# A change to a kernel

A Trainium2 kernel in raw Bass. Each change is traced through the code before it is run; then its result is given, and at the end why.

## The inputs

From the reference program:

~~~python
kernel_name = 'mk_flamingo_gated_d1_seqx_r2_88a314'
~~~

The reference program's inputs, by name, type and shape:

~~~text
x: float32 [4, 2048, 512]
ctx_1024: float32 [4, 128, 512]
g_xattn: float32 [1]
g_ffn: float32 [1]
L0_xattn_Wq: float32 [512, 512]
L0_xattn_bq: float32 [512]
L0_xattn_Wk: float32 [512, 512]
L0_xattn_bk: float32 [512]
L0_xattn_Wv: float32 [512, 512]
L0_xattn_bv: float32 [512]
L0_ffn_Wr: float32 [512, 8]
L0_ffn_br: float32 [8]
L0_ffn_W1: float32 [8, 512, 2048]
L0_ffn_b1: float32 [8, 2048]
L0_ffn_W2: float32 [8, 2048, 512]
L0_ffn_b2: float32 [8, 512]
~~~

## The kernel

This version passes the check below. Parts that the changes do not touch are left out, as marked.

~~~python
from contextlib import ExitStack
import concourse.bass as bass
from concourse import mybir
F32 = mybir.dt.float32
F32R = mybir.dt.float32r
U32 = mybir.dt.uint32
ALU = mybir.AluOpType
ACT = mybir.ActivationFunctionType
AX_X = mybir.AxisListType.X
P = 128
BATCH, SEQ, D = 4, 2048, 512
KEYS = 128
HIDDEN = 2048
EXPERTS = 8
KD = D // P
B32 = 32
NB = P // B32
ROWS = 512
TPB = ROWS // P
BLOCKS = BATCH * SEQ // ROWS
BPS = SEQ // ROWS
TILES = BLOCKS * TPB
TPS = SEQ // P
FC = HIDDEN // P
LEAD = BPS + 1
RING = 4
AHEAD = 3
EPS = 1e-5
NORM = float(D) ** -0.5
BIG = 3.0e38
K_NEWTON = 0.5 ** (1.0 / 3.0)
S_NEWTON = 3.0 * K_NEWTON * K_NEWTON
def gated_block(nc, x, ctx_in, g_xattn, g_ffn, wq, bq, wk, bk, wv, bv, wr, br, w1, b1, w2, b2, ident_in, rank_in, out):
    ctx = ExitStack()
    with ctx:
        def sb(name, shape, dt=F32):
            return ctx.enter_context(nc.sbuf_tensor(name, shape, dt))
        def sem(name):
            return ctx.enter_context(nc.semaphore(name))
        x2_dram = nc.dram_tensor("x2_dram", (TILES, P, D), F32, kind="Internal").ap()
        xn2T_dram = nc.dram_tensor("xn2T_dram", (TILES, P, D), F32, kind="Internal").ap()
        w_raw = sb("w_raw", [P, FC, 2 * D + 1])
        w_hi = sb("w_hi", [P, RING, 2 * D], F32R)
        w_lo = sb("w_lo", [P, RING, 2 * D], F32R)
        b1_cur = sb("b1_cur", [P, FC])
        b2_cur = sb("b2_cur", [P, D])
        xn2T_raw = sb("xn2T_raw", [P, TPB * NB, KD, B32])
        xn2T_hi = sb("xn2T_hi", [P, 2, KD, ROWS], F32R)
        xn2T_lo = sb("xn2T_lo", [P, 2, KD, ROWS], F32R)
        x2_blk = sb("x2_blk", [P, TPB, D])
        h_full = sb("h_full", [P, 2, ROWS])
        h_hi = sb("h_hi", [P, 2, ROWS], F32R)
# ... lines 53 to 61 left out
        gate_x = sb("gate_x", [P, 1])
        gate_f = sb("gate_f", [P, 1])
        eps_c = sb("eps_c", [P, 1])
        lnk_c = sb("lnk_c", [P, 1])
        bk_sb = sb("bk_sb", [P, KD])
        bq_sb = sb("bq_sb", [P, KD])
        x_ring = sb("x_ring", [P, 4, D])
        xn = sb("xn", [P, D])
        xnT = sb("xnT", [P, KD, P])
        neg_s = sb("neg_s", [P, KEYS])
        neg_max = sb("neg_max", [P, 1])
        probs = sb("probs", [P, KEYS])
        p_sum = sb("p_sum", [P, 1])
        p_inv = sb("p_inv", [P, 1])
        coef = sb("coef", [P, 1])
        pT = sb("pT", [P, P])
        xn2 = sb("xn2", [P, D])
        xn2T_st = sb("xn2T_st", [P, 2, NB, KD, B32])
        tile_sum = sb("tile_sum", [P, D])
        blk_sums = sb("blk_sums", [P, NB, KD, BPS])
        stats = [sb(f"stats{n}", [P, 6]) for n in (1, 2)]
        mean_var = sb("mean_var", [P, 2, 2])
# ... lines 84 to 93 left out
        def in_w(at, n):
            per = (2 * D + 1) * FC
            flat = w_raw[:].rearrange("p f n -> p (f n)")
            assert (at + 1) * KD * D <= per
            return flat[:, at * KD * D:at * KD * D + KD * n].rearrange("p (k n) -> p k n", k=KD)
        wk_sb, wq_sb, wv_sb, wqT = (in_w(i, D) for i in range(4))
        bqb, ctxT, kT = in_w(4, P), in_w(5, P), in_w(6, P)
        ctx_seq = in_w(7, P).rearrange("p k n -> p (k n)")
        bv_sb = x2_blk[:, 0, :]
        bank = [ctx.enter_context(nc.psum_tensor(f"bank{i}", [P, 512], F32)) for i in range(8)]
        out_bank = bank[0:4]
        h_bank = bank[4:6]
        BESIDE = dict(s=bank[6], pT=bank[6], o=bank[6], xnT=bank[7], router=bank[7])
        ALONE = dict(s=bank[6], pT=bank[5], o=bank[4], xnT=bank[7], router=bank[5])
        ident_in_sem, wq_in, wv_in, small_in = (sem(n) for n in ("ident_in", "wq_in", "wv_in", "small_in"))
        bk_in, bq_in, router_in = sem("bk_in"), sem("bq_in"), sem("router_in")
        wk_in = [sem(f"wk_in{half}") for half in range(2)]
        wqT_mm, wqT_act, wqT_dve, consts_done = (sem(n) for n in ("wqT_mm", "wqT_act", "wqT_dve", "consts_done"))
        ctx_loaded, ctxT_mm, ctxT_done = sem("ctx_loaded"), sem("ctxT_mm"), sem("ctxT_done")
        k_mm, k_done, m_mm, m_done = (sem(n) for n in ("k_mm", "k_done", "m_mm", "m_done"))
        v_mm, v_done, cb_mm, cb_done = (sem(n) for n in ("v_mm", "v_done", "cb_mm", "cb_done"))
        gates_done, warm_done = sem("gates_done"), sem("warm_done")
        x_loaded = [sem(f"x_loaded{i}") for i in range(4)]
        x2_stored = [sem(f"x2_stored{i}") for i in range(4)]
        xn2T_stored = [sem(f"xn2T_stored{i}") for i in range(2)]
        st_done = [sem(f"st_done{n}") for n in (1, 2)]
        mv_done, lnv_done, yk_done, ysq_done, newton_done, rstd_done = (
            sem(n) for n in ("mv_done", "lnv_done", "yk_done", "ysq_done", "newton_done", "rstd_done"))
        xn_done, xnT_mm, xnT_done = sem("xn_done"), sem("xnT_mm"), sem("xnT_done")
        s_mm, negs_done, s_read, p_done = (sem(n) for n in ("s_mm", "negs_done", "s_read", "p_done"))
        pT_mm, pT_done = sem("pT_mm"), sem("pT_done")
        pinv_done, coef_done, o_mm, x2_done = (sem(n) for n in ("pinv_done", "coef_done", "o_mm", "x2_done"))
        xn2_done, xn2T_done = sem("xn2_done"), sem("xn2T_done")
        tiles_summed = sem("tiles_summed")
        blk_done, seq_done, weighted_done, parts_done, router_mm, logits_done, top_done, reach_done, rank_done, expert_done = (
            sem(n) for n in ("blk_done", "seq_done", "weighted_done", "parts_done", "router_mm", "logits_done", "top_done", "reach_done", "rank_done", "expert_done"))
        w_loaded = [sem(f"w_loaded{f}") for f in range(FC)]
        b2_loaded = sem("b2_loaded")
        w_hi_done, w_lo_done, w_slot_free = sem("w_hi_done"), sem("w_lo_done"), sem("w_slot_free")
        xn2T_loaded, x2_loaded, out_stored = sem("xn2T_loaded"), sem("x2_loaded"), sem("out_stored")
        xhi_done, xlo_done = sem("xhi_done"), sem("xlo_done")
        h_mm, h_bank_free, h_hi_done, h_lo_done = (sem(n) for n in ("h_mm", "h_bank_free", "h_hi_done", "h_lo_done"))
        b2_added, out_mm, out_bank_free = sem("b2_added"), sem("out_mm"), sem("out_bank_free")
        def rows_of(w):
            return w.rearrange("(k p) n -> p k n", p=P)
        def loop(eng, lo, hi):
            return nc.Fori(lo, hi, engines=[eng.engine], hint_back_edge=True)
        def held(eng, v):
            return v if type(v) is int else eng.snap(eng.to_reg(v) if eng.engine == mybir.EngineType.SP else v)
        def wait(eng, s, v):
            if type(v) is not int or v > 0:
                eng.wait_ge(s, v)
        def sequence_of(eng, blk):
            return blk // BPS if type(blk) is int else nc.s_assert_within(eng.snap(blk >> 2), 0, BATCH - 1, skip_runtime_bounds_check_because="the loop ends at a fixed block")
        def parity(eng, blk):
            return at(blk % 2 if type(blk) is int else nc.s_assert_within(eng.snap(blk & 1), 0, 1, skip_runtime_bounds_check_because="the loop ends at a fixed block"), 1)
        def at(start, size):
            return slice(start, start + size) if type(start) is int else bass.ds(start, size)
        block = ctx.enter_context(nc.Block())
        @block.sync
        def _(sp):
            x2_blocks = x2_dram.rearrange("(s t) p n -> s p t n", t=TPB)
            xn2T_blocks = xn2T_dram.rearrange("(s t) (i r) (a kc) -> s a r (t i) kc", t=TPB, r=B32, a=NB)
            def load_x(m, q):
                sp.dma_start(x_ring[:, q, :], x[m, q]).then_inc(x_loaded[q], 16)
            def store_x2(m, q):
                n = held(sp, 4 * m + q + 1)
                wait(sp, x2_done, n)
                sp.dma_start(x2_dram[n - 1], x_ring[:, q, :]).then_inc(x2_stored[q], 16)
            def store_xn2T(m, q):
                n = held(sp, 4 * m + q + 1)
                wait(sp, xn2T_done, n)
                sp.dma_start(xn2T_dram[n - 1], xn2T_st[:, q % 2]).then_inc(xn2T_stored[q % 2], 16)
            def stores(m, q):
                first = type(m) is int and m == 0
                if q > 0:
                    store_x2(m, q - 1)
                elif not first:
                    store_x2(m - 1, 3)
                if q > 1:
                    store_xn2T(m, q - 2)
                elif not first:
                    store_xn2T(m - 1, q + 2)
            def load_ahead(m, q, last=False):
                if type(m) is int and m == 0 and q == 0:
                    load_x(m, 3)
                elif q == 0 or not last:
                    stored, normed = held(sp, 16 * (m + 1) if q else 16 * m), held(sp, 4 * m + q)
                    wait(sp, x2_stored[(q + 3) % 4], stored)
                    wait(sp, xn2_done, normed)
                    if q == 0:
                        load_x(m, 3)
                    else:
                        load_x(m + 1, q - 1)
            def load_ctx(b):
                wait(sp, ctxT_mm, held(sp, b))
                sp.dma_start(ctx_seq, ctx_in[b]).then_inc(ctx_loaded, 16)
            def load_chunks(e, f0, f1, used):
                for f in range(f0, f1):
                    if used is not None:
                        wait(sp, w_lo_done, held(sp, used + f + 1))
                    cols = slice(f * P, (f + 1) * P)
                    sp.dma_start(w_raw[:, f, 0:D].rearrange("p (k n) -> p k n", k=KD),
                                 w1[bass.ds(e, 1), :, cols].rearrange("e (k p) n -> p (e k) n", p=P)).then_inc(w_loaded[f], 16)
                    sp.dma_start(w_raw[:, f, D:2 * D], w2[bass.ds(e, 1), cols, :].rearrange("e p n -> p (e n)")).then_inc(w_loaded[f], 16)
                    with nc.allow_non_contiguous_dma(reason="one bias per partition"):
                        sp.dma_start(w_raw[:, f, 2 * D:2 * D + 1],
                                     b1[bass.ds(e, 1), cols].rearrange("e p -> p e")).then_inc(w_loaded[f], 16)
            def load_b2(e, used):
                if used is not None:
                    wait(sp, b2_added, held(sp, used))
                sp.dma_start(b2_cur[:], b2[bass.ds(e, 1), :].rearrange("e n -> (e n)").partition_broadcast(P)).then_inc(b2_loaded, 16)
            def chosen(m):
                wait(sp, expert_done, held(sp, m - (BPS - 1)))
                return sp.value_load(expert[0:1, m:m + 1], min_val=0, max_val=EXPERTS - 1)
            def load_xn2T(s):
                stored, split = held(sp, 32 * s + 32), held(sp, KD * s)
                for par in range(2):
                    wait(sp, xn2T_stored[par], stored)
                wait(sp, xhi_done, split)
                wait(sp, xlo_done, split)
                for a in range(NB):
                    sp.dma_start(xn2T_raw[a * B32:(a + 1) * B32].rearrange("p t k c -> p t (k c)"),
                                 xn2T_blocks[s, a]).then_inc(xn2T_loaded, 16)
            def store_out(s):
                wait(sp, out_bank_free, held(sp, 4 * s + 8))
                sp.dma_start(out[s], x2_blk[:]).then_inc(out_stored, 16)
            def load_x2(s):
                stored, free = held(sp, 16 * s + 16), held(sp, 16 * s)
                for q in range(TPB):
                    wait(sp, x2_stored[q], stored)
                wait(sp, out_stored, free)
                sp.dma_start(x2_blk[:], x2_blocks[s]).then_inc(x2_loaded, 16)
            def ffn_block(s, att=True, last_att=False, switch=False, closing=False):
                if att:
                    stores(s + LEAD, 0)
                if closing:
                    store_x2(BLOCKS - 1, 3)
                    store_xn2T(BLOCKS - 1, 2)
                if not (type(s) is int and s == 0):
                    store_out(s - 1)
                if type(s) is not int or s < BLOCKS - 1:
                    load_xn2T(s + 1)
                load_x2(s)
                if att:
                    load_ahead(s + LEAD, 0, last_att)
                    stores(s + LEAD, 1)
                if closing:
                    store_xn2T(BLOCKS - 1, 3)
                if switch:
                    e = chosen(s + LEAD)
                    load_chunks(e, 0, 4, FC * s)
                if att:
                    load_ahead(s + LEAD, 1, last_att)
                for q in range(2, TPB):
                    if att:
                        stores(s + LEAD, q)
                    if switch:
                        load_chunks(e, 4 * q - 4, 4 * q, FC * s)
                    if att:
                        load_ahead(s + LEAD, q, last_att)
                if switch:
                    load_chunks(e, 12, 16, FC * s)
                    load_b2(e, 4 * s + 4)
            sp.dma_start(ident[:], ident_in).then_inc(ident_in_sem, 16)
            load_ctx(0)
            for half in range(2):
                cols = slice(half * D // 2, (half + 1) * D // 2)
                sp.dma_start(wk_sb[:, :, cols], rows_of(wk)[:, :, cols]).then_inc(wk_in[half], 16)
            load_x(0, 0)
            with nc.allow_non_contiguous_dma(reason="small vectors, one value per partition"):
                sp.dma_start(bk_sb[:], bk.rearrange("(k p) -> p k", p=P)).then_inc(bk_in, 16)
                sp.dma_start(wq_sb, rows_of(wq)).then_inc(wq_in, 16)
                sp.dma_start(bq_sb[:], bq.rearrange("(k p) -> p k", p=P)).then_inc(bq_in, 16)
# ... lines 268 to 272 left out
            for i in range(NB):
                sp.dma_start(wr_sb[i * B32:(i + 1) * B32].rearrange("p k a e -> p (k a) e"),
                             wr.rearrange("(g r) e -> r g e", r=B32)).then_inc(router_in, 16)
            sp.dma_start(br_sb[:], br[None, :]).then_inc(router_in, 16)
            sp.dma_start(rank_down[:], rank_in).then_inc(router_in, 16)
            load_x(0, 2)
# ... lines 279 to 291 left out
            load_xn2T(0)
            load_ahead(LEAD - 1, 0)
            stores(LEAD - 1, 1)
            load_ahead(LEAD - 1, 1)
            e = chosen(LEAD - 1)
            load_chunks(e, 0, 3, None)
            stores(LEAD - 1, 2)
            load_ahead(LEAD - 1, 2)
            load_chunks(e, 3, 6, None)
            stores(LEAD - 1, 3)
            load_ahead(LEAD - 1, 3)
            load_chunks(e, 6, FC, None)
            load_b2(e, None)
            ffn_block(0)
            with loop(sp, 1, 3) as s:
                ffn_block(s)
            ffn_block(3, switch=True)
            with loop(sp, 4, 7) as s:
                ffn_block(s)
            ffn_block(7, switch=True)
            with loop(sp, 8, 10) as s:
                ffn_block(s)
            ffn_block(10, last_att=True)
            ffn_block(11, att=False, switch=True, closing=True)
            with loop(sp, 12, 15) as s:
                ffn_block(s, att=False)
            ffn_block(15, att=False)
            store_out(15)
            sp.wait_ge(out_stored, 16 * BLOCKS)
            for q in range(4):
                sp.wait_ge(x2_stored[q], 16 * BLOCKS)
            for par in range(2):
                sp.wait_ge(xn2T_stored[par], 32 * BLOCKS)
        @block.tensor
        def _(pe):
            def mm(dst, lhsT, rhs, start, stop):
                return pe.matmul(dst, lhsT, rhs, start=start, stop=stop)
            def transpose_xn(n, bk, q=0, m=0):
                wait(pe, xn_done, n)
                if bk is BESIDE and q == 3:
                    wait(pe, logits_done, held(pe, m - (BPS - 1)))
                for k in range(KD):
                    last = pe.transpose(bk["xnT"][:, k * P:(k + 1) * P], xn[:, k * P:(k + 1) * P], ident[:])
                last.then_inc(xnT_mm, 1)
            def scores(n, bk, b, q):
                wait(pe, xnT_done, n)
                if bk is BESIDE:
                    wait(pe, x2_done, held(pe, n - 1))
                if q == 0:
                    wait(pe, m_done, held(pe, b + 1))
                for k in range(KD):
                    last = mm(bk["s"][:, 0:KEYS], xnT[:, k, :], m_all[:, k, at(b * KEYS, KEYS)], k == 0, k == KD - 1)
                last.then_inc(s_mm, 1)
            def transpose_p(n, bk, q, m):
                wait(pe, p_done, n)
                if bk is ALONE and q == 2 and type(m) is int and m == LEAD - 1:
                    wait(pe, logits_done, 1)
                pe.transpose(bk["pT"][:, 0:P], probs[:], ident[:]).then_inc(pT_mm, 1)
            def attend(n, bk, b, q):
                wait(pe, pT_done, n)
                if bk is ALONE:
                    wait(pe, x2_done, held(pe, n - 1))
                if q == 0:
                    wait(pe, v_done, held(pe, b + 1))
                mm(bk["o"][:], pT[:], v_all[:, at(b, 1), :].rearrange("p o n -> p (o n)"), True, True).then_inc(o_mm, 1)
            def router(m, bk):
                turn = m - (BPS - 1)
                wait(pe, logits_done, turn - 1 if type(turn) is int else held(pe, turn - 1))
                wait(pe, parts_done, held(pe, turn))
                mm(bk["router"][0:1, 0:EXPERTS], ones[:], score_parts[:], True, True).then_inc(router_mm, 1)
            def slot_parts(m, q, bk):
                o_bk = BESIDE if type(m) is int and m == LEAD - 1 and q == TPB - 1 else bk
                n = held(pe, 4 * m + q + 1)
                b = sequence_of(pe, m)
                def part0():
                    transpose_xn(n, bk, q, m)
                def part1():
                    scores(n, bk, b, q)
                def part2():
                    transpose_p(n, bk, q, m)
                    if bk is BESIDE and q == 2:
                        router(m, bk)
                def part3():
                    attend(n, o_bk, b, q)
                return part0, part1, part2, part3
            def ctx_transpose(b):
                wait(pe, ctx_loaded, held(pe, 16 * b + 16))
                wait(pe, v_done, held(pe, b))
                for k in range(KD):
                    last = pe.transpose(bank[0][:, k * P:(k + 1) * P], ctx_seq[:, k * P:(k + 1) * P], ident[:])
                last.then_inc(ctxT_mm, 1)
            def keys_part(b, h0, h1):
                if h0 == 0:
                    wait(pe, ctxT_done, held(pe, b + 1))
# ... lines 386 to 391 left out
            def values_part(b, k0, k1):
                for k in range(k0, k1):
                    last = mm(bank[0][:], ctxT[:, k, :], wv_sb[:, k, :], k == 0, k == KD - 1)
                if k1 == KD:
                    last.then_inc(v_mm, 1)
# ... lines 397 to 405 left out
            def bias_scores(b):
                for h in range(KD):
                    last = mm(bank[1][:, 0:KEYS], bqb[:, h, :], kT[:, h, :], h == 0, h == KD - 1)
                last.then_inc(cb_mm, 1)
            def first_half(b):
                return ([lambda: ctx_transpose(b)] + [lambda h=h: keys_part(b, h, h + 1) for h in range(KD)]
                        + [lambda k=k: values_part(b, k, k + 1) for k in (0, 1)])
            def second_half(b):
                return ([lambda k=k: values_part(b, k, k + 1) for k in (2, 3)]
                        + [lambda d=d: folded_part(b, d, d + 1) for d in range(KD)] + [lambda: bias_scores(b)])
            def keep_clock():
                for _ in range(KD):
                    mm(bank[2][:, 0:P], ident[:], ident[:], True, True)
            def attention_block(m, fill):
                for q in range(TPB):
                    _, part1, part2, part3 = slot_parts(m, q, ALONE)
                    before_scores, after_scores, after_output = fill[q]
                    for piece in before_scores:
                        piece()
                    part1()
                    for piece in after_scores:
                        piece()
                    part2()
                    if not (type(m) is int and m == LEAD - 1 and q == TPB - 1):
                        transpose_xn(held(pe, 4 * m + q + 2), ALONE)
                    part3()
                    if q == 1 and type(m) is int and m == LEAD - 1:
                        router(m, ALONE)
                    for piece in after_output:
                        piece()
            def ffn_up(c, f, xs):
                wait(pe, w_lo_done, held(pe, c + 1))
                wait(pe, h_bank_free, held(pe, c + 1))
                dst, slot = h_bank[f % 2][:], f % RING
                for k in range(KD):
                    hi = w_hi[:, slot, k * P:(k + 1) * P]
                    lo = w_lo[:, slot, k * P:(k + 1) * P]
                    mm(dst, hi, xn2T_hi[:, xs, k, :].rearrange("p o n -> p (o n)"), k == 0, False)
                    mm(dst, hi, xn2T_lo[:, xs, k, :].rearrange("p o n -> p (o n)"), False, False)
                    last = mm(dst, lo, xn2T_hi[:, xs, k, :].rearrange("p o n -> p (o n)"), False, k == KD - 1)
                last.then_inc(h_mm, 1)
            def ffn_down(c, f):
                slot = f % RING
                whi, wlo = w_hi[:, slot, D:2 * D], w_lo[:, slot, D:2 * D]
                n = held(pe, c + 1)
                wait(pe, h_hi_done, n)
                for t in range(TPB):
                    if f == 0:
                        wait(pe, out_bank_free, held(pe, 4 * (c // FC) + t + 1 if type(c) is int else (c >> 2) + t + 1))
                    cols = slice(t * P, (t + 1) * P)
                    mm(out_bank[t][:], h_hi[:, f % 2, cols], whi, f == 0, False)
                    mm(out_bank[t][:], h_hi[:, f % 2, cols], wlo, False, False)
                wait(pe, h_lo_done, n)
                for t in range(TPB):
                    last = mm(out_bank[t][:], h_lo[:, f % 2, t * P:(t + 1) * P], whi, False, f == FC - 1)
                    if f == FC - 1 and t < TPB - 1:
                        last.then_inc(out_mm, 1)
                last.then_inc(w_slot_free, 1)
            def ffn_block(s, att=True, closing=False):
                xs = parity(pe, s)
                wait(pe, xlo_done, held(pe, KD * s + KD))
                for f in range(FC):
                    c = FC * s + f
                    if att and f % 4 == 0:
                        parts = slot_parts(s + LEAD, f // 4, BESIDE)
                    ffn_up(c, f, xs)
                    if f > 0:
                        ffn_down(c - 1, f - 1)
                    if att:
                        parts[f % 4]()
                    if closing and f == 9:
                        router(BLOCKS, BESIDE)
                ffn_down(FC * s + FC - 1, FC - 1)
            def warm_up(n):
                for _ in range(n):
                    mm(bank[7][:, 0:P], probs[:], probs[:], True, True)
            pe.wait_ge(warm_done, 1)
            warm_up(6)
            pe.wait_ge(ident_in_sem, 16)
# ... lines 485 to 499 left out
            folded_part(0, 0, KD)
            pe.wait_ge(router_in, 16 * (NB + 2))
            pe.wait_ge(consts_done, 4)
            bias_scores(0)
# ... lines 504 to 528 left out
        def _(act):
            A = nc.scalar.activation
            def ln_v_of(r):
                wait(act, mv_done, r)
                A(ln_v[:], mean_var[:, :, 1], ACT.Ln, bias=eps_c[:]).then_inc(lnv_done, 1)
            def inverse_roots(r):
                wait(act, lnv_done, r)
                A(y_k[:], ln_v[:], ACT.Exp, bias=lnk_c[:], scale=-0.5).then_inc(yk_done, 1)
                wait(act, yk_done, r)
                A(y_sq[:], y_k[:], ACT.Square).then_inc(ysq_done, 1)
            def exp_scores(n):
                wait(act, s_read, n)
                A(probs[:], neg_s[:], ACT.Exp, bias=neg_max[:], scale=-1.0, accum_out=p_sum[:]).then_inc(p_done, 1)
            def copy_pT(n, bk):
                wait(act, pT_mm, n)
                wait(act, o_mm, held(act, n - 1))
                A(pT[:], bk["pT"][:, 0:P], ACT.Copy).then_inc(pT_done, 1)
            def copy_xnT(n, bk):
                wait(act, xnT_mm, n)
                wait(act, s_mm, held(act, n - 1))
                A(xnT[:].rearrange("p k n -> p (k n)"), bk["xnT"][:], ACT.Copy).then_inc(xnT_done, 1)
            def slot_parts(m, q, bk):
                n = held(act, 4 * m + q + 1)
                def part0():
                    copy_xnT(n, bk)
                def part1():
                    r = held(act, n + 1)
                    ln_v_of(r)
                    if bk is BESIDE:
                        exp_scores(n)
                    inverse_roots(r)
                    if bk is ALONE:
                        exp_scores(n)
                def part2():
                    copy_pT(n, bk)
                return part0, part1, part2
            def copy_ctxT(b):
                wait(act, ctxT_mm, held(act, b + 1))
                A(ctxT.rearrange("p k n -> p (k n)"), bank[0][:], ACT.Copy).then_inc(ctxT_done, 1)
            def copy_folded(b):
                wait(act, m_mm, held(act, b + 1))
                A(m_all[:, :, at(b * KEYS, KEYS)], bank[2][:].rearrange("p (k n) -> p k n", k=KD), ACT.Copy).then_inc(m_done, 1)
            def copy_bias(b):
                wait(act, cb_mm, held(act, b + 1))
                A(cb_all[:, at(b * KEYS, KEYS)], bank[1][:, 0:KEYS], ACT.Copy).then_inc(cb_done, 1)
            def split_hi(c, f, b):
                wait(act, w_loaded[f], held(act, 48 * b + 48))
                wait(act, w_slot_free, held(act, c + 1))
                A(w_hi[:, f % RING, :], w_raw[:, f, 0:2 * D], ACT.Copy).then_inc(w_hi_done, 1)
            def split_xn2T(s, k):
                if k == 0:
                    wait(act, xn2T_loaded, held(act, 64 * s + 64))
                par = parity(act, s)
                A(xn2T_hi[:, par, k, :].rearrange("p o (t n) -> p (o t) n", n=B32), xn2T_raw[:, :, k, :], ACT.Copy).then_inc(xhi_done, 1)
            def hidden(c, f):
                n = held(act, c + 1)
                wait(act, h_mm, n)
                A(h_hi[:, f % 2, :], h_bank[f % 2][:], ACT.Relu, bias=b1_cur[:, f:f + 1], scale=-1.0).then_inc(h_hi_done, 1)
                A(h_full[:, f % 2, :], h_bank[f % 2][:], ACT.Relu, bias=b1_cur[:, f:f + 1], scale=-1.0).then_inc(h_bank_free, 1)
            def ffn_block(s, att=True, last=False, closing=False):
                b = sequence_of(act, s)
                b_next = None if last else sequence_of(act, s + 1)
                for f in range(FC):
                    c = FC * s + f
                    if att and f % 4 == 0:
                        parts = slot_parts(s + LEAD, f // 4, BESIDE)
                    hidden(c, f)
                    if att and f % 4 < 3:
                        parts[f % 4]()
                    if closing and f == 1:
                        ln_v_of(TILES + 2)
                        inverse_roots(TILES + 2)
                    if f + AHEAD < FC:
                        split_hi(c + AHEAD, f + AHEAD, b)
                    elif not last:
                        split_hi(c + AHEAD, f + AHEAD - FC, b_next)
                    if not last and f >= 8 and f % 2 == 0:
                        split_xn2T(s + 1, (f - 8) // 2)
            copy_ctxT(0)
            for h in (0, 2):
                act.wait_ge(wqT_mm, h + 1)
                A(wqT[:, h, :], bank[3 + h][:], ACT.Copy).then_inc(wqT_act, 1)
            act.wait_ge(small_in, 16 * 3)
            A(gates[:], gates[:], ACT.Tanh).then_inc(gates_done, 1)
# ... lines 613 to 617 left out
            copy_bias(0)
            def attention_block(m, ctxT_at=None, folded_at=None, last=False):
                for q in range(TPB):
                    part0, part1, part2 = slot_parts(m, q, ALONE)
                    part0()
                    if q == ctxT_at:
                        copy_ctxT(m + 1)
                    if last and q in (1, 2):
                        split_xn2T(0, 2 * q - 2)
                        split_xn2T(0, 2 * q - 1)
                    if last and q == 3:
                        split_hi(0, 0, 0)
                    part1()
                    part2()
                    if q == folded_at:
                        copy_folded(m)
                        copy_bias(m)
# ... lines 635 to 648 left out
        def _(dve):
            V = nc.vector
            def ln_stats(n, w, src):
                V.bn_stats(stats[w][:], src).then_inc(st_done[w], 1)
            def ln_aggregate(w, last):
                agg = V.bn_aggr(mean_var[:, w, :], stats[w][:])
                if last:
                    agg.then_inc(mv_done, 1)
# ... lines 657 to 664 left out
            def ln_apply(w, src, dst, done):
                V.tensor_scalar(dst, src, mean_var[:, w, 0:1], neg_rstd[:, w:w + 1], ALU.subtract, ALU.mult).then_inc(done, 1)
# ... lines 667 to 673 left out
            def slot_parts(m, q, bk, last_tile=False):
# ... lines 675 to 678 left out
                next_q, prev_q = (q + 1) % 4, (q + 3) % 4
                def part0():
                    if not last_tile:
                        wait(dve, x_loaded[next_q], held(dve, 16 * (m + 1) if q < 3 else 16 * (m + 2)))
                        ln_stats(held(dve, n + 1), 0, x_ring[:, next_q, :])
                    if bk is BESIDE and q == 2:
                        block_sum(m)
                        score_terms(m)
                    if not first:
                        output(held(dve, n - 1), prev_q, bk)
                    if bk is ALONE and q == 2 and type(m) is int and m == LEAD - 1:
                        choose_expert(m, bk)
                def part1():
                    if not first:
                        wait(dve, st_done[1], held(dve, n - 1))
                    if not last_tile:
                        wait(dve, st_done[0], held(dve, n + 1))
                    if q == 0:
                        wait(dve, cb_done, held(dve, b + 1))
                    wait(dve, p_done, held(dve, n - 1))
                    wait(dve, s_mm, n)
                    V.tensor_tensor(neg_s[:], bk["s"][:, 0:KEYS], cb_all[:, keys], ALU.subtract).then_inc(negs_done, 1)
                    if not first:
                        ln_aggregate(1, last_tile)
                    if not last_tile:
                        ln_aggregate(0, True)
                    wait(dve, negs_done, n)
                    V.tensor_reduce(neg_max[:], neg_s[:], AX_X, ALU.min).then_inc(s_read, 1)
                    if bk is ALONE and q == 1 and not (type(m) is int and m == 0):
                        block_sum(m)
                    if bk is ALONE and q == 1 and type(m) is int and m == LEAD - 1:
                        score_terms(m)
                def normed_x2():
                    if not first:
                        wait(dve, xn2T_done, held(dve, n - 2))
                        ln_apply(1, x_ring[:, prev_q, :], xn2[:], xn2_done)
                def part2():
                    ln_rstd(held(dve, n + 1))
                    if bk is BESIDE:
                        normed_x2()
                    if not last_tile:
                        wait(dve, xnT_mm, n)
                        ln_apply(0, x_ring[:, next_q, :], xn[:], xn_done)
                    if bk is ALONE:
                        normed_x2()
                    wait(dve, p_done, n)
                    V.reciprocal(p_inv[:], p_sum[:]).then_inc(pinv_done, 1)
                    wait(dve, pinv_done, n)
                    V.tensor_scalar(coef[:], p_inv[:], gate_x[:], NORM, ALU.mult, ALU.mult).then_inc(coef_done, 1)
                    if bk is BESIDE and q == 2:
                        choose_expert(m, bk)
                def part3():
                    if not first:
                        if q > 0:
                            transpose_xn2(held(dve, n - 1), q - 1, m)
                        else:
                            transpose_xn2(held(dve, n - 1), 3, m - 1)
                return part0, part1, part2, part3
            def add_bk(b):
                wait(dve, k_mm, held(dve, b + 1))
                V.tensor_tensor(kT, bank[1][:].rearrange("p (k n) -> p k n", k=KD),
                                bk_sb[:].rearrange("p (k o) -> p k o", o=1).to_broadcast([P, KD, P]), ALU.add).then_inc(k_done, 1)
            def add_bv(b):
                wait(dve, v_mm, held(dve, b + 1))
                V.tensor_tensor(v_all[:, at(b, 1), :].rearrange("p o n -> p (o n)"), bank[0][:], bv_sb, ALU.add).then_inc(v_done, 1)
            def attention_block(m, bk_after=None, bv_after=None):
                for q in range(TPB):
                    for part in slot_parts(m, q, ALONE):
                        part()
                    if q == bv_after:
                        add_bv(m)
                    if q == bk_after:
                        add_bk(m + 1)
            def transpose_xn2(n, q, m):
                wait(dve, xn2T_stored[q % 2], held(dve, 32 * m + 16 * (q // 2)))
                wait(dve, tiles_summed, held(dve, 3 * m + (-1, 0, 1, 1)[q]))
                wait(dve, xn2_done, n)
                V.transpose(xn2T_st[:, q % 2].bitcast(U32), xn2[:].rearrange("p (k a c) -> p a k c", k=KD, a=NB).bitcast(U32)).then_inc(xn2T_done, 1)
            def block_sum(m):
                in_seq = (m - 1) % BPS if type(m) is int else nc.s_assert_within(dve.snap((m + (BPS - 1)) & (BPS - 1)), 0, BPS - 1, skip_runtime_bounds_check_because="the loop ends at a fixed block")
                wait(dve, tiles_summed, held(dve, 3 * m))
                V.reduce_sum(blk_sums[:, :, :, at(in_seq, 1)].rearrange("p a k o -> p (a k) o"),
                             tile_sum[:].rearrange("p (g c) -> p g c", c=B32), AX_X).then_inc(blk_done, 1)
            def score_terms(m):
                mv = held(dve, m - (BPS - 1))
# ... lines 764 to 771 left out
            def choose_expert(m, bk):
                mv = held(dve, m - (BPS - 1))
                wait(dve, router_mm, mv)
                V.scalar_tensor_tensor(out=logits[:], in0=bk["router"][0:1, 0:EXPERTS], scalar=-1.0 / SEQ, in1=br_sb[:],
                                       op0=ALU.mult, op1=ALU.add).then_inc(logits_done, 1)
                wait(dve, logits_done, mv)
                V.reduce_max(top[:], logits[:], AX_X).then_inc(top_done, 1)
                wait(dve, top_done, mv)
# ... lines 780 to 785 left out
            def hidden_lo(c, f):
                wait(dve, h_bank_free, held(dve, c + 3))
                V.tensor_tensor(h_lo[:, f % 2, :], h_full[:, f % 2, :], h_hi[:, f % 2, :].bitcast(F32),
                                ALU.subtract).then_inc(h_lo_done, 1)
# ... lines 790 to 795 left out
            def add_b2(s, t):
                if t == 0:
                    wait(dve, x2_loaded, held(dve, 16 * s + 16))
                    wait(dve, b2_loaded, held(dve, 16 * (s // BPS + 1) if type(s) is int else 16 * ((s >> 2) + 1)))
                V.scalar_tensor_tensor(out=x2_blk[:, t, :], in0=b2_cur[:], scalar=gate_f[:], in1=x2_blk[:, t, :],
                                       op0=ALU.mult, op1=ALU.add).then_inc(b2_added, 1)
            def finish(s, t):
                if t < TPB - 1:
                    wait(dve, out_mm, held(dve, (TPB - 1) * s + t + 1))
                else:
                    wait(dve, w_slot_free, held(dve, RING + FC * s + FC))
                V.scalar_tensor_tensor(out=x2_blk[:, t, :], in0=out_bank[t][:], scalar=gate_f[:], in1=x2_blk[:, t, :],
                                       op0=ALU.mult, op1=ALU.add).then_inc(out_bank_free, 1)
            def ffn_block(s, att=True, last_att=False, last=False, closing=False):
                for f in range(FC):
                    c = FC * s + f
                    if att and f % 4 == 0:
                        parts = slot_parts(s + LEAD, f // 4, BESIDE, last_att and f == 12)
                    hidden_lo(c, f)
                    if att:
                        parts[f % 4]()
                    if closing and f == 0:
                        output(TILES, 3, BESIDE)
                    if closing and f == 1:
                        wait(dve, st_done[1], TILES)
                        ln_aggregate(1, True)
                    if closing and f == 3:
                        wait(dve, xn2T_done, TILES - 1)
                        ln_rstd(TILES + 2)
                        ln_apply(1, x_ring[:, 3, :], xn2[:], xn2_done)
                        transpose_xn2(TILES, 3, BLOCKS - 1)
                    if closing and f == 8:
                        block_sum(BLOCKS)
                        score_terms(BLOCKS)
                    if closing and f == 9:
                        choose_expert(BLOCKS, BESIDE)
                    if not last and f >= 8 and f % 2 == 0:
                        split_xn2T(s + 1, (f - 8) // 2)
                    if f >= 8 and f % 2 == 1:
                        add_b2(s, (f - 9) // 2)
                wait(dve, b2_added, held(dve, TPB * s + TPB))
                for t in range(TPB):
                    finish(s, t)
# ... lines 839 to 851 left out
            for h in (1, 3):
                dve.wait_ge(wqT_mm, h + 1)
                V.tensor_copy(wqT[:, h, :], bank[3 + h][:]).then_inc(wqT_dve, 1)
            dve.wait_ge(bq_in, 16)
            V.tensor_copy(bqb, bq_sb[:].rearrange("p (k o) -> p k o", o=1).to_broadcast([P, KD, P])).then_inc(consts_done, 1)
# ... lines 857 to 860 left out
            V.tensor_copy(gate_f[:], gates[:, 1:2]).then_inc(consts_done, 1)
            dve.wait_ge(router_in, 16 * (NB + 2))
            add_bv(0)
            dve.wait_ge(consts_done, 5)
# ... lines 865 to 877 left out
        def _(pool):
            def add_tile(m, q):
                total, stage = tile_sum[:], xn2T_st[:].rearrange("p o a k c -> p o (a k c)")
                if q == 1 and not (type(m) is int and m == 0):
                    wait(pool, blk_done, held(pool, m))
                if q > 1:
                    wait(pool, tiles_summed, held(pool, 3 * m + q - 1))
                wait(pool, xn2T_done, held(pool, 4 * m + q + 1))
                nc.gpsimd.tensor_tensor(total, stage[:, 0] if q == 1 else total, stage[:, q % 2], ALU.add).then_inc(tiles_summed, 1)
            for q in range(1, TPB):
                add_tile(0, q)
            with loop(pool, 1, LEAD - 1) as m:
                for q in range(1, TPB):
                    add_tile(m, q)
            for k in range(KD):
                pool.wait_ge(xhi_done, k + 1)
                nc.gpsimd.tensor_tensor(xn2T_lo[:, 0, k, :].rearrange("p (t n) -> p t n", n=B32), xn2T_raw[:, :, k, :],
                                        xn2T_hi[:, 0, k, :].rearrange("p (t n) -> p t n", n=B32).bitcast(F32),
                                        ALU.subtract).then_inc(xlo_done, 1)
            add_tile(LEAD - 1, 1)
            def ffn_block(s, end_before=True, begin=True):
                for f in range(FC):
                    wait(pool, w_hi_done, held(pool, FC * s + f + 1))
                    nc.gpsimd.tensor_tensor(w_lo[:, f % RING, :], w_raw[:, f, 0:2 * D],
                                            w_hi[:, f % RING, :].bitcast(F32), ALU.subtract)
                    nc.gpsimd.tensor_copy(b1_cur[:, f:f + 1], w_raw[:, f, 2 * D:2 * D + 1]).then_inc(w_lo_done, 1)
                    if end_before and f in (2, 5):
                        add_tile(s + LEAD - 1, 2 if f == 2 else 3)
                    if begin and f == 14:
                        add_tile(s + LEAD, 1)
            with loop(pool, 0, BLOCKS - LEAD) as s:
                ffn_block(s)
            ffn_block(BLOCKS - LEAD, begin=False)
            with loop(pool, BLOCKS - LEAD + 1, BLOCKS) as s:
                ffn_block(s, end_before=False, begin=False)
LN_K = -0.23104906018664842
_INS = ["x", "ctx_1024", "g_xattn", "g_ffn", "L0_xattn_Wq", "L0_xattn_bq", "L0_xattn_Wk", "L0_xattn_bk",
        "L0_xattn_Wv", "L0_xattn_bv", "L0_ffn_Wr", "L0_ffn_br", "L0_ffn_W1", "L0_ffn_b1", "L0_ffn_W2", "L0_ffn_b2"]
def kernel(**inputs):
# ... lines 917 to 921 left out
    for name in _INS:
# ... lines 923 to 926 left out
        args.append(nc.dram_tensor(f"in_{name}", a.shape, mybir.dt.from_np(a.dtype), kind="ExternalInput").ap())
    arrays["identity"] = np.eye(P, dtype=np.float32)
    args.append(nc.dram_tensor("identity", (P, P), F32, kind="ExternalInput").ap())
    arrays["rank_down"] = np.arange(EXPERTS, 0, -1, dtype=np.float32)[None, :]
    args.append(nc.dram_tensor("rank_down", (1, EXPERTS), F32, kind="ExternalInput").ap())
    out = nc.dram_tensor("out", (BLOCKS, TPB, P, D), F32, kind="ExternalOutput").ap()
# ... lines 933 to 936 left out
~~~

## The check

Each version is built for the chip and then run in the instruction-level simulator with its race detector on. The run must end, and the outputs must be finite and agree with the reference within bounds. A version can fail by a data race, a semaphore race, a deadlock, NaN or inf, wrong values, a read of memory that it has not written, or a refusal by the build. The simulator fills memory that was never written with NaN and refuses most reads of bytes that still belong to an earlier tile.

## Change 1, to the kernel above

~~~diff
--- before.py
+++ after.py
@@ -38,6 +38,7 @@
         def sem(name):
             return ctx.enter_context(nc.semaphore(name))
         x2_dram = nc.dram_tensor("x2_dram", (TILES, P, D), F32, kind="Internal").ap()
+        xnT_dram = nc.dram_tensor("xnT_dram", (2, B32, NB, KD, NB, B32), F32, kind="Internal").ap()
         xn2T_dram = nc.dram_tensor("xn2T_dram", (TILES, P, D), F32, kind="Internal").ap()
         w_raw = sb("w_raw", [P, FC, 2 * D + 1])
         w_hi = sb("w_hi", [P, RING, 2 * D], F32R)
@@ -68,6 +69,7 @@
         x_ring = sb("x_ring", [P, 4, D])
         xn = sb("xn", [P, D])
         xnT = sb("xnT", [P, KD, P])
+        xnT_st = sb("xnT_st", [P, NB, KD, B32])
         neg_s = sb("neg_s", [P, KEYS])
         neg_max = sb("neg_max", [P, 1])
         probs = sb("probs", [P, KEYS])
@@ -103,7 +105,7 @@
         bank = [ctx.enter_context(nc.psum_tensor(f"bank{i}", [P, 512], F32)) for i in range(8)]
         out_bank = bank[0:4]
         h_bank = bank[4:6]
-        BESIDE = dict(s=bank[6], pT=bank[6], o=bank[6], xnT=bank[7], router=bank[7])
+        BESIDE = dict(s=bank[6], pT=bank[6], o=bank[6], router=bank[7])
         ALONE = dict(s=bank[6], pT=bank[5], o=bank[4], xnT=bank[7], router=bank[5])
         ident_in_sem, wq_in, wv_in, small_in = (sem(n) for n in ("ident_in", "wq_in", "wv_in", "small_in"))
         bk_in, bq_in, router_in = sem("bk_in"), sem("bq_in"), sem("router_in")
@@ -119,6 +121,7 @@
         st_done = [sem(f"st_done{n}") for n in (1, 2)]
         mv_done, lnv_done, yk_done, ysq_done, newton_done, rstd_done = (
             sem(n) for n in ("mv_done", "lnv_done", "yk_done", "ysq_done", "newton_done", "rstd_done"))
+        xnT_st_done, xnT_stored, xnT_loaded = sem("xnT_st_done"), sem("xnT_stored"), sem("xnT_loaded")
         xn_done, xnT_mm, xnT_done = sem("xn_done"), sem("xnT_mm"), sem("xnT_done")
         s_mm, negs_done, s_read, p_done = (sem(n) for n in ("s_mm", "negs_done", "s_read", "p_done"))
         pT_mm, pT_done = sem("pT_mm"), sem("pT_done")
@@ -185,6 +188,16 @@
                         load_x(m, 3)
                     else:
                         load_x(m + 1, q - 1)
+            def turn_xn(n, q):
+                turn = held(sp, n - (LEAD * TPB - 1))
+                wait(sp, xnT_st_done, turn)
+                for i in range(NB):
+                    sp.dma_start(xnT_dram[q % 2][:, :, :, i, :].rearrange("r a k c -> r (a k) c"),
+                                 xnT_st[i * B32:(i + 1) * B32].rearrange("p a k c -> p (a k) c")).then_inc(xnT_stored, 16)
+                wait(sp, xnT_stored, held(sp, 64 * n - 64 * (LEAD * TPB - 1)))
+                wait(sp, s_mm, held(sp, n + 0))
+                sp.dma_start(xnT[:].rearrange("p k n -> p (k n)"),
+                             xnT_dram[q % 2].rearrange("r a k i c -> a r (k i c)")).then_inc(xnT_loaded, 16)
             def load_ctx(b):
                 wait(sp, ctxT_mm, held(sp, b))
                 sp.dma_start(ctx_seq, ctx_in[b]).then_inc(ctx_loaded, 16)
@@ -237,6 +250,7 @@
                 load_x2(s)
                 if att:
                     load_ahead(s + LEAD, 0, last_att)
+                    turn_xn(4 * (s + LEAD) + 1, 1)
                     stores(s + LEAD, 1)
                 if closing:
                     store_xn2T(BLOCKS - 1, 3)
@@ -245,6 +259,7 @@
                     load_chunks(e, 0, 4, FC * s)
                 if att:
                     load_ahead(s + LEAD, 1, last_att)
+                    turn_xn(4 * (s + LEAD) + 2, 2)
                 for q in range(2, TPB):
                     if att:
                         stores(s + LEAD, q)
@@ -252,6 +267,8 @@
                         load_chunks(e, 4 * q - 4, 4 * q, FC * s)
                     if att:
                         load_ahead(s + LEAD, q, last_att)
+                        if not (last_att and q == TPB - 1):
+                            turn_xn(4 * (s + LEAD) + q + 1, (q + 1) % 4)
                 if switch:
                     load_chunks(e, 12, 16, FC * s)
                     load_b2(e, 4 * s + 4)
@@ -300,6 +317,7 @@
             load_chunks(e, 3, 6, None)
             stores(LEAD - 1, 3)
             load_ahead(LEAD - 1, 3)
+            turn_xn(LEAD * TPB, 0)
             load_chunks(e, 6, FC, None)
             load_b2(e, None)
             ffn_block(0)
@@ -326,15 +344,16 @@
         def _(pe):
             def mm(dst, lhsT, rhs, start, stop):
                 return pe.matmul(dst, lhsT, rhs, start=start, stop=stop)
-            def transpose_xn(n, bk, q=0, m=0):
+            def transpose_xn(n, bk):
                 wait(pe, xn_done, n)
-                if bk is BESIDE and q == 3:
-                    wait(pe, logits_done, held(pe, m - (BPS - 1)))
                 for k in range(KD):
                     last = pe.transpose(bk["xnT"][:, k * P:(k + 1) * P], xn[:, k * P:(k + 1) * P], ident[:])
                 last.then_inc(xnT_mm, 1)
             def scores(n, bk, b, q):
-                wait(pe, xnT_done, n)
+                if bk is ALONE:
+                    wait(pe, xnT_done, n)
+                else:
+                    wait(pe, xnT_loaded, held(pe, 16 * (n - LEAD * TPB)))
                 if bk is BESIDE:
                     wait(pe, x2_done, held(pe, n - 1))
                 if q == 0:
@@ -363,8 +382,6 @@
                 o_bk = BESIDE if type(m) is int and m == LEAD - 1 and q == TPB - 1 else bk
                 n = held(pe, 4 * m + q + 1)
                 b = sequence_of(pe, m)
-                def part0():
-                    transpose_xn(n, bk, q, m)
                 def part1():
                     scores(n, bk, b, q)
                 def part2():
@@ -373,7 +390,7 @@
                         router(m, bk)
                 def part3():
                     attend(n, o_bk, b, q)
-                return part0, part1, part2, part3
+                return part1, part2, part3
             def ctx_transpose(b):
                 wait(pe, ctx_loaded, held(pe, 16 * b + 16))
                 wait(pe, v_done, held(pe, b))
@@ -418,7 +435,7 @@
                     mm(bank[2][:, 0:P], ident[:], ident[:], True, True)
             def attention_block(m, fill):
                 for q in range(TPB):
-                    _, part1, part2, part3 = slot_parts(m, q, ALONE)
+                    part1, part2, part3 = slot_parts(m, q, ALONE)
                     before_scores, after_scores, after_output = fill[q]
                     for piece in before_scores:
                         piece()
@@ -471,8 +488,8 @@
                     ffn_up(c, f, xs)
                     if f > 0:
                         ffn_down(c - 1, f - 1)
-                    if att:
-                        parts[f % 4]()
+                    if att and f % 4 > 0:
+                        parts[f % 4 - 1]()
                     if closing and f == 9:
                         router(BLOCKS, BESIDE)
                 ffn_down(FC * s + FC - 1, FC - 1)
@@ -550,7 +567,8 @@
             def slot_parts(m, q, bk):
                 n = held(act, 4 * m + q + 1)
                 def part0():
-                    copy_xnT(n, bk)
+                    if bk is ALONE:
+                        copy_xnT(n, bk)
                 def part1():
                     r = held(act, n + 1)
                     ln_v_of(r)
@@ -717,7 +735,10 @@
                     if bk is BESIDE:
                         normed_x2()
                     if not last_tile:
-                        wait(dve, xnT_mm, n)
+                        if bk is ALONE:
+                            wait(dve, xnT_mm, n)
+                        else:
+                            wait(dve, xnT_st_done, held(dve, n - LEAD * TPB))
                         ln_apply(0, x_ring[:, next_q, :], xn[:], xn_done)
                     if bk is ALONE:
                         normed_x2()
@@ -733,6 +754,8 @@
                             transpose_xn2(held(dve, n - 1), q - 1, m)
                         else:
                             transpose_xn2(held(dve, n - 1), 3, m - 1)
+                    if not last_tile and (bk is BESIDE or (type(m) is int and m == LEAD - 1 and q == TPB - 1)):
+                        turn_xn(n + 1, n - (LEAD * TPB - 1))
                 return part0, part1, part2, part3
             def add_bk(b):
                 wait(dve, k_mm, held(dve, b + 1))
@@ -749,6 +772,11 @@
                         add_bv(m)
                     if q == bk_after:
                         add_bk(m + 1)
+            def turn_xn(n, turn):
+                if type(turn) is not int or turn > 1:
+                    wait(dve, xnT_stored, held(dve, 64 * turn - 64))
+                wait(dve, xn_done, n if type(n) is int else held(dve, n))
+                V.transpose(xnT_st[:].bitcast(U32), xn[:].rearrange("p (k a c) -> p a k c", k=KD, a=NB).bitcast(U32)).then_inc(xnT_st_done, 1)
             def transpose_xn2(n, q, m):
                 wait(dve, xn2T_stored[q % 2], held(dve, 32 * m + 16 * (q // 2)))
                 wait(dve, tiles_summed, held(dve, 3 * m + (-1, 0, 1, 1)[q]))
~~~

### Trace

1. Hunks in order.
 - New DRAM tensor `xnT_dram` (2,32,4,4,4,32), with axes slot, r, a, k, i, c.
 - New SBUF tensor `xnT_st` [128,4,4,32], 2 KiB per partition.
 - `BESIDE` loses its `xnT` bank; bank 7 keeps the router.
 - Three new semaphores: `xnT_st_done`, `xnT_stored`, `xnT_loaded`.
 - SP gains `turn_xn` (four stores, one load), called four times a block, once before `ffn_block(0)`, and not for the last tile.
 - PE loses the BESIDE transpose with its `logits_done` wait. `scores` waits on `xnT_loaded` when BESIDE. Part lists lose an entry.
 - ACT skips `copy_xnT` when BESIDE.
 - DVE changes the wait before `ln_apply` into `xn`, and adds a block transpose in `part3`.

2. Layout: does the round trip give the transpose? With input view (a k c), DVE's 32x32 blocks give `xnT_st[32i+r, a, k, c] = xn[32i+c, 128k+32a+r]`. The store for i puts it at `xnT_dram[r,a,k,i,c]`. The load view `"r a k i c -> a r (k i c)"` fills partition 32a+r, column 128k+32i+c. That is token 32i+c, feature 128k+32a+r, which `scores` wants. DRAM strides are r 2048, a 512, k 128, i 32, c 1, so both (a k) in the store and (k i c) in the load merge. The values stay exact.

3. Operand legality. The transpose uses the same view shapes and U32 bitcast as `transpose_xn2`, SBUF to SBUF. The load pairs a [128,512] destination with a [4,32,512] source. Sizes agree at 65536 elements, and `store_xn2T` already pairs [P,D] with [P,4,4,32], so differing ranks are accepted there. Here it is the partition dimension that lies opposite the split. The SBUF pattern as written keeps partitions in dim 0 alone, as the Trainium skill's SBUF page demands; the split pattern is on DRAM. Nothing printed refuses it, though it is the least familiar form. The runs are contiguous 128 B or 2 KiB.

4. Numbering. LEAD=5, so LEAD*TPB=20. DVE slot n=20 (m=4, q=3) calls `turn_xn(21, 1)`. SP's prologue `turn_xn(20, 0)` has turn 1, waits `xnT_stored` 1280-1216=64 and `s_mm` 20, then loads, and `xnT_loaded` becomes 16. PE `scores(21)` waits 16*(21-20)=16. Next, SP `turn_xn(21,1)` is turn 2, with stored 128 and `s_mm` 21; `scores(22)` waits 32. Middle, m=9, q=2, n=39: turn 20, stored 1280, loaded 320 for tile 40, whose wait is 16*20=320. Last: slot 63 gives turn 44 for tile 64. DVE's slot 64 has `last_tile`, so no turn; SP skips `last_att and q == TPB - 1`. The counts match.

5. Are the buffers reused safely?
 - `xnT_st`: DVE waits `xnT_stored` at 64*turn-64, the full increments of the previous four stores. Later stores cannot add to that count, since they need this transpose's `xnT_st_done`.
 - `xnT`: the load waits `s_mm` n, the scores reading the old contents. Tile 20's ACT copy precedes `scores(20)` by `xnT_done`.
 - DRAM slot: the q arguments run 0,1,2,3,0, so slots alternate. Turn t+2 overwrites turn t's slot; before that SP passed turn t+1's `s_mm` wait, which implies the scores that waited for turn t's load.
 - DRAM read after write: the load follows the full 64 of its turn, which is the ordering the skill's DMA page requires rather than queue order.

6. `xn` itself. Slot n overwrites tile n with tile n+1. At n=20 the ALONE wait `xnT_mm` 20 covers the PE read. From n=21 the wait is `xnT_st_done` n-20, the turn of tile n: 1 at n=21. `turn_xn` waits `xn_done` n before reading, so the same-engine read after write has its semaphore, as the Trainium skill's VectorE page asks.

7. Removed waits. The PE `logits_done` wait guarded bank 7 against a transpose that no longer exists there. `router` still waits `logits_done` turn-1 before rewriting bank 7. Its first BESIDE write follows tile 20's copy out of bank 7, through `xnT_done` 20 and PE order. Bank 6 sharing rests on `x2_done` n-1, `p_done` and `pT_done`, all kept. On ACT, `exp_scores` is ordered by `s_read`, and probs' old reader by the earlier `pT_mm` wait; neither leaned on `copy_xnT`.

8. PE part indices: `parts[f % 4 - 1]` at f%4 = 1,2,3 gives scores, transpose_p, attend, the same positions as before. `attention_block` unpacks three. The ALONE transpose of tile 21 was already skipped at m=4, q=3.

9. Can SP's blocking waits close a cycle? Before `turn_xn(4m+1,1)` come stores and loads depending on earlier blocks or, for `stores(m,0)`, on `x2_done` 4m from slot (m,0) part0, plus `load_ahead(m,0)` with `xn2_done` 4m, set in slot (m,0) part2, ahead of part3's turn. DVE slot (m,0) needs x tile (m,1), issued in `load_ahead(m-1,2)`, and scores fed by the previous turn. `transpose_xn2` in slots q=0..3 needs stores issued by `stores(m-1,3)`, `stores(m,0)`, `stores(m,1)`, `stores(m,2)`; each precedes the corresponding SP turn. After the turn, `stores(m,1)` needs `x2_done` 4m+1, from slot (m,1) part0, ahead of that slot's scores.

10. Chunk loads on SP: with `switch`, chunks 0..3 go out before `turn_xn(4m+2)`, and ACT needs 0..2 only at f=13..15. Chunks 12..15 and `load_b2` follow turn 4m+4, whose DVE part is at f=15; block s needs none of them, and `add_b2` comes after. In the prologue, turn 1 precedes chunks 6 and up. Slot 20 needs tiles_summed 13 from Pool's `add_tile(4,1)`, issued before Pool's weight work, and ACT there needs chunk 0 only. No cycle appears.

11. Space grows 2 KiB per partition. Part of the tensors is left out, so a full total cannot be formed. Unseen parts of `slot_parts`, `output`, `ln_rstd` and `choose_expert` are not guessed at.

12. Weighing: no race, missing writer or cycle was found. The riskiest new access is the load into `xnT` from the reused DRAM slot, closed by `wait(sp, xnT_stored, held(sp, 64 * n - 64 * (LEAD * TPB - 1)))` and `wait(sp, s_mm, held(sp, n + 0))`. The remaining doubt is the builder's handling of the [4,32,512] source. The forecast is a pass.

Verdict before the run: it passes the check (chance of passing: 82 in 100).

### Result

The version deadlocked.

~~~text
DeadlockException: Deadlock detected!
simulate(): machine quiescent with 16 timeline(s) still parked — deadlock:
  Core 0: DVE waits for PE, PE waits for SP, SP waits for DVE.
  The program has branches, so an instruction said to be still to come may never run.
  Core 0: DVE is stuck at I-6688 (TensorTensor, kernel.py:718): s_mm (Sem150)
~~~

## Trying a fix

The message has DVE at the `neg_s` TensorTensor on `s_mm`, PE behind SP, and SP behind DVE. It prints no counts. In `ffn_block(3, switch=True)`, m is 8. `turn_xn(33, 1)` loads tile 34; then `chosen(8)` waits for `expert_done` 5. DVE's `choose_expert(8, bk)` runs in part2 of q 2, tile 35, after part1 has waited for `s_mm` 35. PE's `scores(35)` needs `xnT_loaded` 240, which only `turn_xn(34, 2)` supplies, and change 1 put that call behind `chosen`. The cycle closes. The repair must load tile 35 before SP waits for the expert. Moving `chosen` and its chunks below that turn keeps every wait. Block 7 shares the code; block 11 has no attention, and the prologue's tiles are copied by ACT.

~~~diff
--- before.py
+++ after.py
@@ -255,10 +255,10 @@
                 if closing:
                     store_xn2T(BLOCKS - 1, 3)
+                if att:
+                    load_ahead(s + LEAD, 1, last_att)
+                    turn_xn(4 * (s + LEAD) + 2, 2)
                 if switch:
                     e = chosen(s + LEAD)
                     load_chunks(e, 0, 4, FC * s)
-                if att:
-                    load_ahead(s + LEAD, 1, last_att)
-                    turn_xn(4 * (s + LEAD) + 2, 2)
                 for q in range(2, TPB):
                     if att:
~~~

SP now supplies tile 35 before it waits for the expert chosen in that tile's slot. `turn_xn(34, 2)` needs only slot 34, whose input came from `turn_xn(33, 1)`. `turn_xn(35, 3)` still follows and is not needed by `choose_expert(8, bk)`. Chunks 0 to 3 still precede the turn for tile 36, and ACT wants them from f 13. No count or space changes. A race or wrong value behind the deadlock remains possible, but a pass is likely. Chance of passing: 86 in 100.

The patched version passed the check.

The pass confirms that running turn 15 ahead of `chosen(8)` breaks the cycle; the patched version was not run on a chip. The line that raises `expert_done` is left out, so placing it in `choose_expert` was an inference. The patch cures the fault and keeps the whole change. Only the order on SP changes, in blocks 3 and 7: `chosen` and chunks 0 to 3 now come after the turn for the tile in whose slot the expert is chosen. No other place needs mending.

## Why change 1 failed

The deciding rule comes from the code: a blocking wait on an in-order queue must not need work queued behind it.

Before the change `chosen` stood in the same place, but PE and ACT made `xnT`, so `scores(35)` needed nothing later on SP.

A chip would hang too (not run); the Trainium skill's page on hangs lists unsatisfiable waits as a cause.

The trace in hindsight. Step 10 went wrong. Its words "with `switch`, chunks 0..3 go out before `turn_xn(4m+2)`" give the true order, but it treated those lines as loads only and passed over `e = chosen(s + LEAD)`, whose `wait(sp, expert_done, held(sp, m - (BPS - 1)))` is printed.

Step 9 had asked about SP's blocking waits, but listed only stores, loads and `load_ahead`. It left the wait in `chosen` out.

The printed code pointed to the answer, though the line that raises `expert_done` is among those left out: the `part2` that calls `choose_expert(m, bk)` follows a `part1` that waits for `s_mm`. "No cycle appears" was therefore false, and step 12 built on it.

The counts in step 4 hold: they show each wait has its increments, not that SP reaches them. The patched version leaves them all as they were.

To carry over. When work that a consumer needs is moved onto an in-order queue, list every blocking wait ahead of it on that queue, those inside helpers such as `chosen` included, and check that none depends on that consumer.
